# A change to a kernel

A Trainium2 kernel in raw Bass. Each change is traced through the code before it is run; then its result is given, and at the end why.

## The inputs

The reference program's inputs, by name, type and shape:

~~~text
dense_ctx: float32 [2048, 16]
ids: int32 [2048, 8]
tbl_0: float32 [1250, 1024]
tbl_1: float32 [1000, 1024]
tbl_2: float32 [1250, 1024]
tbl_3: float32 [12500, 1024]
tbl_4: float32 [1000, 1024]
tbl_5: float32 [1250, 1024]
tbl_6: float32 [12500, 1024]
tbl_7: float32 [1250, 1024]
W_top1: float32 [1040, 512]
b_top1: float32 [512]
W_top2: float32 [512, 256]
b_top2: float32 [256]
W_top3: float32 [256, 1]
L0_rec_Wn1: float32 [1024, 1024]
L0_rec_bn1: float32 [1024]
L0_rec_Wn2: float32 [1024, 1024]
L0_rec_bn2: float32 [1024]
L0_rec_Wa1: float32 [2048, 1024]
L0_rec_ba1: float32 [1024]
L0_rec_Wa2: float32 [1024, 1024]
L0_rec_ba2: float32 [1024]
L0_rec_Wo1: float32 [2048, 1024]
L0_rec_bo1: float32 [1024]
L0_rec_Wo2: float32 [1024, 1024]
L0_rec_bo2: float32 [1024]
L0_rec_not_idx: int32 [2]
L0_rec_and_pairs: int32 [2, 2]
L0_rec_or_pairs: int32 [1, 2]
~~~

## The kernel

This version passes the check below. Parts that the changes do not touch are left out, as marked.

~~~python
from contextlib import ExitStack
import numpy as np
import concourse.bass as bass
from concourse import mybir
B, F, H = 2048, 8, 1024
D, M1, M2 = 16, 512, 256
TABLE_ROWS = [1250, 1000, 1250, 12500, 1000, 1250, 12500, 1250]
TABLE_START = [sum(TABLE_ROWS[:f]) for f in range(F)]
ALL_ROWS = sum(TABLE_ROWS)
NOTS, AND_PAIRS, OR_PAIRS = 2, 2, 1
P = 128
KT = H // P
MT1, MT2 = M1 // P, M2 // P
BLOCK = 512
BLOCKS = B // BLOCK
RT = BLOCK // P
TILES = B // P
# ... lines 18 to 21 left out
C_PT = C_PX + SLOTS
# ... lines 23 to 30 stand in the diff
S_W3 = S_T2 + MT2
S_COLS = S_W3 + MT2
RING = 4
G_FOLD = 2 * KT
G_NOT = NOTS * 2 * KT
G_AND = AND_PAIRS * KT + MT1
G_OR = KT + 2 * MT1
G0_NOT = G_FOLD
G0_AND = G0_NOT + BLOCKS * G_NOT
G0_OR = G0_AND + BLOCKS * G_AND
R_NOT, R_AND, R_OR = NOTS * RT, 2 * AND_PAIRS * RT, 3 * RT
R0_NOT = RT
R0_AND = R0_NOT + BLOCKS * R_NOT + 2 * RT
R0_OR = R0_AND + BLOCKS * R_AND
T_OR = MT1 + MT2 + 1
T_STORES = 16 * (1 + BLOCKS * NOTS * RT // 2)
# ... lines 47 to 54 left out
U_N1, U_N2, U_FA, U_FO, U_WT, U_X, U_H, U_ALL, U_RA, U_RO, U_REM, U_JOB = 0, 1, 2, 3, 4, 5, 7, 9, 10, 11, 12, 13
# ... lines 56 to 59 left out
def build(nc, table, ids, fields, consts, smalls, bn2, wn1, wn2, pair_w, w2ta, w2to, wt1, wt1d,
          wt2, dense_t, out):
    fp32, fp16, i32 = mybir.dt.float32, mybir.dt.float16, mybir.dt.int32
    ALU, ACT, AX = mybir.AluOpType, mybir.ActivationFunctionType, mybir.AxisListType
    MAX = bass.bass_isa.ReduceOp.max
    ctx = ExitStack()
    with ctx:
        def sb(name, shape, dt=fp32):
            return ctx.enter_context(nc.sbuf_tensor(name, shape, dt))
        def sem(name):
            return ctx.enter_context(nc.semaphore(name))
        def dram(name, shape, dt=fp32):
            return nc.dram_tensor(name, shape, dt, kind="Internal").ap()
        t_rows = dram("t_rows", (NOTS * B, H))
        and_dram = dram("and_dram", (BLOCKS * P, MT1 * BLOCK))
        pair_split = dram("pair_split", (PAIR_SLICES, P, 2 * SLICE), fp16)
# ... lines 76 to 82 stand in the diff
        Fw = sb("Fw", [P, 2 * KT * M1], fp16)
        Wt = sb("Wt", [P, 2 * KT * M1], fp16)
        rows = sb("rows", [P, 2, H])
        acc = sb("acc", [P, MT1, BLOCK])
        tmp = sb("tmp", [P, 2, BLOCK])
        side = sb("side", [P, 2, BLOCK])
        cst = sb("cst", [P, K_COLS])
# ... lines 90 to 93 left out
        rem_w = sb("rem_w", [P, F + NOTS])
# ... lines 95 to 99 left out
        up = sb("up", [P, 16])
# ... lines 101 to 103 left out
        slice_max = sb("slice_max", [P, PAIR_SLICES])
        slice_down = sb("slice_down", [P, PAIR_SLICES])
        u_pair = sb("u_pair", [P, PAIR_SLICES])
# ... lines 107 to 113 stand in the diff
        Ts = Wt[:, :].rearrange("p (s h n) -> p s h n", s=KT // 2, h=2)
# ... lines 115 to 120 left out
        not_rows = as_rows(2).rearrange("p (s n) -> p s n", n=H)
        first_rows = [as_rows(3 - n // RT)[:, n % RT * H:(n % RT + 1) * H] for n in range(2 * RT)]
        job_in_f = as_rows(3)[:, 0:SLICE]
        job_out = as_rows(3)[:, SLICE:2 * SLICE].bitcast(fp16).rearrange("p (h n) -> p h n", h=2)
# ... lines 125 to 133 stand in the diff
        seen = [rows[:, 1, :], side_row]
# ... lines 135 to 141 stand in the diff
        fold_in = [sem(f"fold_in{s}") for s in range(RING)]
# ... lines 143 to 147 left out
        t_stored = [sem(f"t_stored{s}") for s in range(2)]
# ... lines 149 to 152 left out
        sp_holds = sem("sp_holds")
# ... lines 154 to 159 left out
        not_in = [sem(f"not_in{s}") for s in range(RT)]
# ... lines 161 to 163 left out
        row_in = [sem(f"row_in{s}") for s in range(2)]
        first_in = [sem(f"first_in{n}") for n in range(2 * RT)]
        wt_out, wt_back = sem("wt_out"), sem("wt_back")
        rem_stored = [sem(f"rem_stored{s}") for s in range(2)]
        rem_in, rem_t_in = sem("rem_in"), [sem(f"rem_t_in{j}") for j in range(NOTS)]
        rem_step, rem_summed = sem("rem_step"), sem("rem_summed")
        mm_full = sem("mm_full")
        act_freed = sem("act_freed")
        dve_freed = sem("dve_freed")
# ... lines 173 to 181 stand in the diff
        acc_step = sem("acc_step")
# ... lines 183 to 188 stand in the diff
                         fields.partition_broadcast(P)).then_inc(ints_in, 16)
            sp.dma_start(small[:, :], smalls).then_inc(smalls_in, 16)
            sp.dma_start(T32, wt1.rearrange("p (k n) -> p k n", k=KT)).then_inc(wt_in, 16)
            for n in range(G_FOLD):
                if n >= RING:
                    sp.wait_ge(mm_full, n - RING + 1)
                w = w2ta if n < KT else w2to
                sp.dma_start(fold_w[:, n % RING, :, :].rearrange("p k m -> p (k m)"), w[n % KT]).then_inc(fold_in[n % RING], 16)
                if n == 1:
                    sp.dma_start(W[:, 0:KT * 2 * H].bitcast(fp32), wn1).then_inc(wn1_in, 16)
                if n == RING:
# ... lines 200 to 206 stand in the diff
            sp.wait_ge(lo_done, IN_WT + KT // 2)
            sp.dma_start(wt_split, Wt[:, :]).then_inc(wt_out, 16)
            def job_load(i, c):
                sp.wait_ge(job_lo, i * 4 + (c + 1))
                sp.dma_start(job_in_f, pair_w[bass.ds(i * 4 + c, 1), :, :].rearrange("a p n -> (a p) n")).then_inc(job_read, 16)
# ... lines 212 to 215 left out
            def rem_store(i, t):
                sp.wait_ge(seen_done, i * SEEN + (1 + (t + 1) * F))
                sp.dma_start(rem_rows[bass.ds(i * BLOCK + t * P, P), :], rem_acc[:, t % 2, :]).then_inc(rem_stored[t % 2], 16)
            with sp.Fori(0, BLOCKS) as i:
                for j in range(NOTS):
                    job_load(i, 2 * j)
# ... lines 222 to 227 stand in the diff
                            job_store(i, 2 * j + 1)
                        g = G0_NOT + j * 2 * KT + KT + 2 * bt + 1
                        sp.wait_ge(act_freed, i * G_NOT + (g + 1))
                        sp.dma_start(t_rows[bass.ds(i * BLOCK + (j * B + bt * P), P), :],
                                     t_out[:, bt % 2, :]).then_inc(t_stored[bt % 2], 16)
                    rem_store(i, 2 * j + 1)
# ... lines 234 to 260 stand in the diff
                sp.wait_ge(tl_full, i * T_OR + 1)
                sp.wait_ge(y_out, i * 16 + 16)
# ... lines 263 to 270 stand in the diff
        @block.gpsimd
        def _(pool):
            def hold(what, value):
                pool.wait_ge(what, value)
                pool.sem_inc(pool_holds, 1)
# ... lines 276 to 278 left out
            def pair_row(tile, slot, buf, n, i=None, per=0):
                gather(rows[:, buf, :], table, ALL_ROWS - 1,
                       stage[:, tile // RT, tile % RT, C_PX + slot:C_PX + slot + 1]).then_inc(x_in[buf], 16)
# ... lines 282 to 296 left out
            with pool.Fori(0, BLOCKS) as i:
# ... lines 298 to 300 left out
                pool.tensor_copy(stage[:, 0, :, :], idx[:, bass.ds(i * RT, RT), :]).then_inc(staged, 1)
                pool.tensor_copy(stage[:, 1, :, :], idx[:, bass.ds(i * RT + RT, RT), :]).then_inc(staged, 1)
                hold(staged, i * 2 + 2)
                for j in range(NOTS):
                    asked = 5 + 3 * j
                    if j == 0:
                        hold(lo_done, IN_WT + KT // 2)
# ... lines 308 to 314 stand in the diff
                            if k == at:
# ... lines 316 to 320 left out
                        else:
                            hold(seen_done, i * SEEN + n)
                        gather(seen[n % 2], table, ALL_ROWS - 1,
                               stage[:, 0, t, C_ALL + f:C_ALL + f + 1]).then_inc(seen_in[n % 2], 16)
# ... lines 325 to 331 stand in the diff
                first_table(n)
            over_partitions(X_ALL, 1, 5 + 3 * NOTS * BLOCKS + 1)
            for s in range(2):
                hold(t_stored[s], T_STORES)
            for n in range(2 * RT):
                hold(first_in[n], 16)
                gather(first_rows[n], t_rows, NOTS * B - 1,
                       idx[:, n % RT, C_PT + n // RT:C_PT + n // RT + 1]).then_inc(first_in[n], 16)
# ... lines 340 to 351 stand in the diff
            used = BLOCKS * R_AND // 2
            with pool.Fori(0, BLOCKS) as i:
                for s in range(2):
                    hold(row_in[s], i * (16 * RT) + 16 * used)
                pool.tensor_copy(stage[:, 0, :, :], idx[:, bass.ds(i * RT, RT), :]).then_inc(staged, 1)
# ... lines 357 to 376 stand in the diff
                    if second_half and q == len(pairs) // 2:
                        second_half()
                    for pa, pb in ((0, 0), (0, 1), (1, 0)):
                        last = pe.matmul(bank, a(pa), b(pb), start=(n == 0), stop=(n == 3 * len(pairs) - 1))
                        n += 1
                return last
            for n in range(G_FOLD):
# ... lines 384 to 386 left out
                for k in range(KT):
                    last = pe.matmul(mm[:, n % RING, :], fold_w[:, n % RING, k, :], T32[:, k, :],
                                     start=(k == 0), stop=(k == KT - 1))
                last.then_inc(mm_full, 1)
            pe.wait_ge(bvec_ready, 1)
            for m in range(MT1):
                for k in range(KT):
                    last = pe.matmul(tl[:, 0, m:m + 1], T32[:, k, m * P:(m + 1) * P], bvec[:, k:k + 1],
# ... lines 395 to 407 stand in the diff
                        g = G0_NOT + j * 2 * KT + m
                        pe.wait_ge(act_freed, i * G_NOT + (g - RING + 1))
                        products(mm[:, g % RING, :],
                                 [(lambda h, k=k: W_not[:, m, h, k * P:(k + 1) * P],
                                   lambda h, k=k: X[:, j, h, k, :]) for k in range(KT)]).then_inc(mm_full, 1)
# ... lines 413 to 420 stand in the diff
                            g = G0_NOT + j * 2 * KT + KT + 2 * bt + nh
                            pe.wait_ge(act_freed, i * G_NOT + (g - RING + 1))
                            products(mm[:, g % RING, :],
                                     [(lambda h, k=k: Hb[:, h, k, bt * P:(bt + 1) * P],
                                       lambda h, k=k: W_not[:, KT + k, h, nh * HALF:(nh + 1) * HALF])
                                      for k in range(KT)]).then_inc(mm_full, 1)
            def pair_group(bank, m, s0, second_half=None):
                return products(mm[:, bank, :],
                                [(lambda h, k=k: W_pair[:, m, h, k * P:(k + 1) * P],
                                  lambda h, k=k: X[:, s0 + k // KT, h, k % KT, :]) for k in range(2 * KT)],
                                second_half)
            def top_group(bank, m, weights, x):
# ... lines 433 to 465 stand in the diff
                        pe.wait_ge(dve_freed, i * (2 * MT1) + (MT1 + m + 1))
# ... lines 467 to 477 stand in the diff
                pe.wait_ge(wt_back, 16)
                for m in range(MT1):
                    for q, (weights, x) in enumerate(((Ts, X[:, 2, :, :, :]), (Fs, Hb))):
# ... lines 481 to 487 left out
                        top_group(n % RING, m, weights, x).then_inc(mm_full, 1)
                        if q:
# ... lines 490 to 497 stand in the diff
                    for k in range(MT1):
                        last = pe.matmul(tl[:, m % 2, :], wt2s[:, k, m * P:(m + 1) * P], acc[:, k, :],
                                         start=(k == 0), stop=(k == MT1 - 1))
                    last.then_inc(tl_full, 1)
                pe.wait_ge(tl_freed, i * T_OR + (MT1 + MT2 + 1))
                for k in range(MT2):
                    last = pe.matmul(tl[0:1, 0, :], small[:, S_W3 + k:S_W3 + k + 1], tmp[:, k, :],
                                     start=(k == 0), stop=(k == MT2 - 1))
                last.then_inc(tl_full, 1)
# ... lines 507 to 518 stand in the diff
                A(dst, mm[:, n % RING, :], ACT.Copy).then_inc(act_freed, 1)
            def split_in_place(n, hi, whole, scale, ready):
# ... lines 521 to 523 left out
                A(copied[n % 2], whole, ACT.Copy).then_inc(copy_done, 1)
                act.wait_ge(copy_done, n + 1)
                A(hi, copied[n % 2], ACT.Copy, scale=up[:, scale:scale + 1]).then_inc(hi_done, 1)
            def slice_of(n):
# ... lines 528 to 530 left out
                src, c, base, ready = ((Fs, U_FA, IN_FA, 3) if n < IN_FO else
# ... lines 532 to 534 left out
            def split(n):
                hi, whole, scale, ready = slice_of(n)
# ... lines 537 to 543 left out
            for n in range(RING):
                split(IN_FA + n)
# ... lines 546 to 557 stand in the diff
                A(job_out[:, 0, :], job_in_f, ACT.Copy,
                  scale=up[:, U_JOB + c % 2:U_JOB + c % 2 + 1]).then_inc(job_hi, 1)
            with act.Fori(0, BLOCKS) as i:
                for j in range(NOTS):
                    for m in range(KT):
                        g = G0_NOT + j * 2 * KT + m
                        act.wait_ge(mm_full, i * G_NOT + (g + 1))
                        act.wait_ge(h_split, i * (NOTS * KT) + max(j * KT + m, 1))
                        for dst in (Hb[:, 0, m, :], tmp[:, m % 2, :]):
                            last = A(dst, mm[:, g % RING, :], ACT.Relu, bias=b_not[:, j, m:m + 1],
                                     scale=u[:, V_NOT1 + j:V_NOT1 + j + 1])
                        last.then_inc(act_freed, 1)
                        if m == 4:
# ... lines 571 to 595 stand in the diff
                        for dst in dsts:
# ... lines 597 to 604 stand in the diff
                    act.wait_ge(mm_full, i * G_AND + (g + 1))
                    A(acc[:, m, :], mm[:, g % RING, :], ACT.Copy,
                      scale=u[:, V_TOPA:V_TOPA + 1]).then_inc(act_freed, 1)
# ... lines 608 to 613 stand in the diff
            with act.Fori(0, BLOCKS) as i:
                for m in range(KT):
                    act.wait_ge(mm_full, i * G_OR + (G0_OR + m + 1))
# ... lines 617 to 619 left out
                    for dst in (Hb[:, 0, m, :], tmp[:, m % 2, :]):
                        last = A(dst, mm[:, m % RING, :], ACT.Relu, bias=b_pair[:, 1, m:m + 1],
# ... lines 622 to 631 stand in the diff
                    act.wait_ge(tl_full, i * T_OR + (1 + MT1 + m + 1))
                    A(tmp[:, m, :], tl[:, m % 2, :], ACT.Relu,
                      bias=small[:, S_T2 + m:S_T2 + m + 1]).then_inc(tl_freed, 1)
                act.wait_ge(tl_full, i * T_OR + (1 + T_OR))
                A(acc[0:1, 0, :], tl[0:1, 0, :], ACT.Copy).then_inc(y_ready, 1)
                act.wait_ge(y_ready, i + 2)
                act.sem_inc(tl_freed, 1)
        @block.vector
        def _(dve):
# ... lines 641 to 740 left out
            def col(t, c):
                return t[:, c:c + 1]
# ... lines 743 to 805 left out
            scale_from(U_FA, col(all_max, X_FA))
# ... lines 807 to 821 stand in the diff
            dve.wait_ge(max_known, 5)
            scale_from(U_FO, col(all_max, X_FO))
# ... lines 824 to 830 stand in the diff
                                   in1=small[:, S_T1:S_T1 + MT1], op0=ALU.mult, op1=ALU.add).then_inc(c1_ready, 1)
# ... lines 832 to 835 left out
            dve.wait_ge(wt_out, 16)
            def hidden_lo(m, count, i, per):
                dve.wait_ge(act_freed, i * per + count)
                V.tensor_tensor(Hb[:, 1, m, :], tmp[:, m % 2, :], Hb[:, 0, m, :], ALU.subtract).then_inc(h_split, 1)
# ... lines 840 to 854 left out
            with dve.Fori(0, BLOCKS) as i:
                for j in range(NOTS):
# ... lines 857 to 874 left out
                    for m in range(KT):
# ... lines 876 to 882 left out
                        if m in (0, 1, 3, 6):
                            t = (0, 1, 3, 6).index(m)
                            dve.wait_ge(not_in[t], i * (16 * NOTS) + 16 * (j + 2))
# ... lines 886 to 891 left out
                            slot_scales(1 - j, i, PER)
# ... lines 893 to 899 stand in the diff
                            g = G0_NOT + j * 2 * KT + KT + 2 * bt + nh
                            dve.wait_ge(mm_full, i * G_NOT + (g + 1))
# ... lines 902 to 907 stand in the diff
                        if bt == 1:
                            job_scale(2 * j + 1)
                        if bt:
# ... lines 911 to 918 left out
            dve.sem_inc(max_asked, 1)
            dve.wait_ge(max_known, 5 + 3 * NOTS * BLOCKS + 1)
            x_all = col(all_max, X_ALL)
# ... lines 922 to 928 stand in the diff
                step(V.tensor_scalar(bound, bound, x_all, float(2 * H), ALU.mult, ALU.mult))
                step(V.tensor_tensor(bound, bound, col(all_max, bias), ALU.add))
                step(V.tensor_scalar(bound, bound, float(pairs_n), None, ALU.mult))
# ... lines 932 to 937 left out
            for dst, a, b in ((V_TOPA, U_RA, U_FA), (V_TOPO, U_RO, U_FO), (V_TOPR, U_REM, U_WT)):
                step(V.tensor_tensor(col(u, dst), col(down, a), col(down, b), ALU.mult))
            dve.sem_inc(scaled, 1)
            with dve.Fori(0, BLOCKS) as i:
# ... lines 942 to 947 stand in the diff
                            t, p0 = tmp[:, m % 2, :], 3 * m
                            dve.wait_ge(act_freed, i * G_AND + (g + 1))
                            V.tensor_tensor(t, t, Hb[:, 0, m, :], ALU.add).then_inc(pair_step, 1)
                            dve.wait_ge(pair_step, i * (3 * KT) + (p0 + 1))
                            V.tensor_tensor(t, t, Hb[:, 1, m, :], ALU.add).then_inc(pair_step, 1)
                            dve.wait_ge(pair_step, i * (3 * KT) + (p0 + 2))
# ... lines 954 to 975 stand in the diff
                        n = 2 * m + q
                        dve.wait_ge(mm_full, i * G_OR + (G0_OR + KT + n + 1))
                        V.scalar_tensor_tensor(out=acc[:, m, :], in0=mm[:, n % RING, :], scalar=col(u, c),
                                               in1=acc[:, m, :], op0=ALU.mult, op1=ALU.add).then_inc(acc_step, 1)
# ... lines 980 to 993 stand in the diff
def by_partition(w):
    k, n = w.shape
    return np.ascontiguousarray(w.reshape(k // P, P, n).transpose(1, 0, 2)).reshape(P, k // P * n)
def kernel(**inputs):
    import concourse.bacc as bacc
    from concourse.bass_utils import run_bass_kernel_spmd
    a = {k: np.asarray(v) for k, v in inputs.items()}
    consts = np.zeros((P, K_COLS), np.float32)
    consts[:, K_FIELD:K_FIELD + F] = np.arange(F)
# ... lines 1003 to 1009 stand in the diff
# ... lines 1010 to 1035 left out
~~~

## The check

Each version is built for the chip and then run in the instruction-level simulator with its race detector on. The run must end, and the outputs must be finite and agree with the reference within bounds. A version can fail by a data race, a semaphore race, a deadlock, NaN or inf, wrong values, a read of memory that it has not written, or a refusal by the build. The simulator fills memory that was never written with NaN and refuses most reads of bytes that still belong to an earlier tile. The race detector takes semaphore waits and drains, with what follows from them, as order. Queue order serves between TensorE's matmuls and transposes, except in the row-tile case below; on another engine it does not order a compute instruction's write after an earlier compute instruction's read, whatever the distance. It also counts as data races, when nothing orders them, two engines on one PSUM bank and 32-partition quadrant, reads included; two matmuls from different row tiles of one tiling mode into one bank and quadrant; and two Pool instructions in which different Q7 cores both read or both write the same 16 partitions, the cores being counted from each operand's start partition. A wait on an engine's compute instruction covers its earlier compute instructions. Most reads of SBUF or PSUM bytes last written under another tensor's name are refused, padding included.

## Change 1, to the kernel above

~~~diff
--- before.py
+++ after.py
@@ -23,8 +23,8 @@
 C_ALL = C_PT + SLOTS
 COLS = C_ALL + F
 SKIP = 1 << 20
-K_FIELD, K_START, K_LAST, K_ROW, K_IDENT = 0, F, 2 * F, 3 * F, 3 * F + TILES
-K_COLS = K_IDENT + P
+K_FIELD, K_START, K_LAST, K_ROW = 0, F, 2 * F, 3 * F
+K_COLS = K_ROW + TILES
 S_N1, S_A1, S_O1, S_A2, S_O2 = 0, KT, 2 * KT, 3 * KT, 4 * KT
 S_T1 = 5 * KT
 S_T2 = S_T1 + MT1
@@ -76,7 +76,7 @@
         fo_split = dram("fo_split", (P, 2 * KT * M1), fp16)
         wt_split = dram("wt_split", (P, 2 * KT * M1), fp16)
         rem_rows = dram("rem_rows", (B, H))
-        token = dram("token", (7, P))
+        token = dram("token", (7, K_COLS))
         W = sb("W", [P, 16 * 2 * H], fp16)
         X = sb("X", [P, 4, 2, KT, BLOCK], fp16)
         Hb = sb("Hb", [P, 2, KT, BLOCK], fp16)
@@ -107,7 +107,7 @@
         b_not = sb("b_not", [P, NOTS, KT])
         b_pair = sb("b_pair", [P, 2, KT])
         field_run = sb("field_run", [P, 2])
-        ident = cst[:, K_IDENT:K_IDENT + P]
+        halves = sb("halves", [P, 2 * H], fp16)
         W_not = W[:, :].rearrange("p (s h n) -> p s h n", s=16, h=2)
         W_pair = W[:, :].rearrange("p (s h n) -> p s h n", s=KT, h=2)
         Fs = Fw[:, :].rearrange("p (s h n) -> p s h n", s=KT // 2, h=2)
@@ -125,9 +125,13 @@
         Fo32 = as_rows(3).rearrange("p (k n) -> p k n", k=KT)
         Fos = X[:, 3, :, :, :].rearrange("p h k n -> p (h k n)").rearrange("p (s h n) -> p s h n", s=KT // 2, h=2)
         rem_area = as_rows(3).rearrange("p (s n) -> p s n", n=H)
-        rem_sum, rem_t = rem_area[:, 0, :], [rem_area[:, 1 + j, :] for j in range(NOTS)]
+        rem_sum, rem_t = rem_area[:, 0, :], rem_area[:, 1, :]
         rem_acc = Wt[:, :].bitcast(fp32).rearrange("p (s n) -> p s n", n=H)
         wt2s = rem_area[:, 3, :].rearrange("p (k n) -> p k n", k=MT1)
+        pieces_first = acc[:, :, :].rearrange("p m n -> p (m n)").bitcast(fp16).rearrange("p (s n) -> p s n", n=2 * H)
+        first_halves = [pieces_first[:, s, :] for s in range(2)]
+        row_halves = [halves[:, :], rem_acc[:, 2, :].bitcast(fp16)]
+        or_halves = [halves[:, :], rem_area[:, 2, :].bitcast(fp16)]
         t_out = acc[:, :, :].rearrange("p m n -> p (m n)").rearrange("p (s n) -> p s n", n=H)
         bnb = rows[:, 0, :]
         side_row = side[:, :, :].rearrange("p a n -> p (a n)")
@@ -135,7 +139,6 @@
         copied = [rows[:, 1, :], side_row]
         wt1ds, dens = side[0:D, 0, :], side[0:D, 1, :]
         mm = ctx.enter_context(nc.psum_tensor("mm", [P, RING, BLOCK], fp32))
-        tp = ctx.enter_context(nc.psum_tensor("tp", [P, 2, BLOCK], fp32))
         tl = ctx.enter_context(nc.psum_tensor("tl", [P, 2, BLOCK], fp32))
         consts_in, smalls_in, ints_in = sem("consts_in"), sem("smalls_in"), sem("ints_in")
         bn2_in, wt_in = sem("bn2_in"), sem("wt_in")
@@ -173,9 +176,8 @@
         biased = sem("biased")
         h_split = sem("h_split")
         pair_step = sem("pair_step")
+        high, taken = sem("high"), sem("taken")
         turned = [sem("turned_a"), sem("turned_b")]
-        high = [sem("high_a"), sem("high_b")]
-        taken = [sem("taken_a"), sem("taken_b")]
         tl_full, tl_freed = sem("tl_full"), sem("tl_freed")
         h1_ready = sem("h1_ready")
         c1_ready, y_ready = sem("c1_ready"), sem("y_ready")
@@ -183,6 +185,10 @@
         block = ctx.enter_context(nc.Block())
         @block.sync
         def _(sp):
+            def turn(parts, r, slot, t, i=None, per=0):
+                sp.wait_ge(taken, (r if i is None else i * per + r) + 1)
+                sp.dma_start_transpose(X[:, slot, :, :, t * P:(t + 1) * P].rearrange("p h k b -> p (h k) b"),
+                                       parts[r % 2]).then_inc(turned[r % 2], 16)
             sp.dma_start(cst[:, :], consts).then_inc(consts_in, 16)
             sp.dma_start(scr[:, 0:TILES * F].bitcast(i32), ids).then_inc(ints_in, 16)
             sp.dma_start(scr[:, TILES * F:TILES * F + F].bitcast(i32),
@@ -200,7 +206,9 @@
                     sp.dma_start(W[:, KT * 2 * H:2 * KT * 2 * H].bitcast(fp32), wn2).then_inc(wn2_in, 16)
                     sp.dma_start(bnb, bn2.partition_broadcast(P)).then_inc(bn2_in, 16)
                     for q, s in enumerate(t_stored + [and_out, y_out, job_stored] + rem_stored):
-                        sp.dma_start(token[q:q + 1, :], consts[0:1, 0:P]).then_inc(s, 16)
+                        sp.dma_start(token[q:q + 1, :], consts[0:1, :]).then_inc(s, 16)
+            for t in range(RT):
+                turn(first_halves, t, 0, t)
             sp.wait_ge(lo_done, IN_FO + KT // 2)
             sp.dma_start(fo_split, X[:, 3, :, :, :].rearrange("p h k n -> p (h k n)")).then_inc(fo_out, 16)
             sp.wait_ge(fo_out, 16)
@@ -222,6 +230,9 @@
                     job_store(i, 2 * j)
                     job_load(i, 2 * j + 1)
                     for bt in range(RT):
+                        if bt < RT // 2:
+                            for t in (2 * bt, 2 * bt + 1):
+                                turn(row_halves, R0_NOT + j * RT + t, 1 - j, t, i, R_NOT)
                         if bt == 1:
                             rem_store(i, 2 * j)
                         if bt == 2:
@@ -234,27 +245,35 @@
             sp.wait_ge(job_stored, 16 * (1 + PAIR_SLICES))
             def pair_slice(m, q):
                 sp.dma_start(W_pair[:, m, :, :].rearrange("p h n -> p (h n)"), pair_split[q]).then_inc(slice_in[m], 16)
-            for m in range(KT):
-                if m == 2:
-                    for n in range(2 * RT):
-                        sp.wait_ge(first_in[n], 32)
+            for m in range(2):
+                sp.wait_ge(mm_full, G0_NOT + (BLOCKS - 1) * G_NOT + 2 * KT + 2 * m + 2)
+                pair_slice(m, m)
+            for n in range(2 * RT):
+                turn(row_halves, R0_AND - 2 * RT + n, n // RT, n % RT)
+            for m in range(2, KT):
                 sp.wait_ge(mm_full, (G0_NOT + (BLOCKS - 1) * G_NOT + 2 * KT + 2 * m + 2) if m < KT // 2 else G0_AND)
                 pair_slice(m, m)
+            with sp.Fori(0, BLOCKS) as i:
+                for n in range(R_AND):
+                    pair, m = n // (2 * RT), n % (2 * RT)
+                    turn(row_halves, R0_AND + n, 2 * (1 - pair) + m // RT, m % RT, i, R_AND)
             sp.wait_ge(wt_out, 16)
             for s in range(2):
-                sp.wait_ge(t_stored[s], T_STORES)
                 sp.wait_ge(rem_stored[s], R_STORES)
+                sp.wait_ge(turned[s], 8 * R0_OR)
             sp.dma_start(Wt[:, :], wt_split).then_inc(wt_back, 16)
             for m in range(KT):
                 sp.wait_ge(mm_full, G0_AND + (BLOCKS - 1) * G_AND + KT + m + 1)
                 pair_slice(m, KT + m)
             sp.wait_ge(mm_full, G0_OR - MT1)
             def rem_load(i, t):
-                sp.wait_ge(turned[1], i * R_OR + (R0_OR - 2 * RT if t == 0 else R0_OR + t))
+                sp.wait_ge(taken, i * R_OR + (R0_OR - 2 * RT if t == 0 else R0_OR + t))
                 sp.dma_start(rem_sum, rem_rows[bass.ds(i * BLOCK + t * P, P), :]).then_inc(rem_in, 16)
                 sp.wait_ge(rem_summed, i * RT + (t + 1))
                 for j in range(NOTS):
-                    sp.dma_start(rem_t[j], t_rows[bass.ds(i * BLOCK + (j * B + t * P), P), :]).then_inc(rem_t_in[j], 16)
+                    if j:
+                        sp.wait_ge(rem_step, i * (NOTS * RT) + (NOTS * t + j))
+                    sp.dma_start(rem_t, t_rows[bass.ds(i * BLOCK + (j * B + t * P), P), :]).then_inc(rem_t_in[j], 16)
             with sp.Fori(0, BLOCKS) as i:
                 rem_load(i, 0)
                 sp.wait_ge(and_out, 16 * (1 + BLOCKS))
@@ -263,8 +282,12 @@
                 sp.sem_inc(sp_holds, 1)
                 sp.dma_start(dens, dense_t[:, bass.ds(i * BLOCK, BLOCK)]).then_inc(dense_in, 16)
                 sp.dma_start(acc[:, :, :].rearrange("p m n -> p (m n)"), and_dram[bass.ds(i * P, P), :]).then_inc(and_in, 16)
-                for t in range(1, RT):
-                    rem_load(i, t)
+                for t in range(RT):
+                    turn(or_halves, R0_OR + t, 2, t, i, R_OR)
+                    if t + 1 < RT:
+                        rem_load(i, t + 1)
+                for n in range(2 * RT):
+                    turn(or_halves, R0_OR + RT + n, n // RT, n % RT, i, R_OR)
                 sp.wait_ge(y_ready, i + 2)
                 sp.dma_start(out.rearrange("b o -> o b")[:, bass.ds(i * BLOCK, BLOCK)], acc[0:1, 0, :]).then_inc(y_out, 16)
             sp.wait_ge(y_out, 16 * (1 + BLOCKS))
@@ -308,7 +331,7 @@
                     for k in range(SEEN // NOTS):
                         if k == 2:
                             for t in range(RT):
-                                hold(turned[1], i * R_NOT + (j * RT + t + 1))
+                                hold(taken, i * R_NOT + (j * RT + t + 1))
                                 gather(not_rows[:, t, :], table, ALL_ROWS - 1,
                                        stage[:, j, t, C_NOT + 1 - j:C_NOT + 2 - j]).then_inc(not_in[t], 16)
                         for q, (at, c) in enumerate(((4, X_JOB), (7, X_ROW + 1 - j), (8, X_JOB + 1))):
@@ -325,7 +348,7 @@
             hold(job_stored, 16 * (1 + PAIR_SLICES))
             def first_table(n):
                 if n >= RT:
-                    hold(turned[1], R0_AND - 4 * RT + n + 1)
+                    hold(taken, R0_AND - 4 * RT + n + 1)
                 gather(first_rows[n], table, ALL_ROWS - 1,
                        idx[:, n % RT, C_PX + n // RT:C_PX + n // RT + 1]).then_inc(first_in[n], 16)
             for n in range(RT):
@@ -340,12 +363,12 @@
                 if n < RT:
                     first_table(RT + n)
             with pool.Fori(0, BLOCKS) as i:
-                hold(turned[1], i * R_AND + R0_AND)
+                hold(taken, i * R_AND + R0_AND)
                 pool.tensor_copy(stage[:, 0, :, :], idx[:, bass.ds(i * RT, RT), :]).then_inc(staged, 1)
                 pool.tensor_copy(stage[:, 1, :, :], idx[:, bass.ds(i * RT + RT, RT), :]).then_inc(staged, 1)
                 hold(staged, i * 2 + (2 * BLOCKS + 2))
                 for n in range(R_AND):
-                    hold(turned[1], i * R_AND + (R0_AND + n - 1))
+                    hold(taken, i * R_AND + (R0_AND + n - 1))
                     pair = 1 - n // (2 * RT)
                     pair_row((1 - pair) * RT + n % RT, 2 * pair + n // RT % 2, n % 2,
                              n // 2, i, 16 * R_AND // 2)
@@ -357,20 +380,15 @@
                 pool.tensor_copy(stage[:, 1, :, :], idx[:, bass.ds(i * RT + RT, RT), :]).then_inc(staged, 1)
                 hold(staged, i * 2 + (4 * BLOCKS + 2))
                 for n in range(2 * RT):
-                    hold(turned[1], i * R_OR + (R0_OR + (RT if n > 1 else 0) + n - 1))
+                    hold(taken, i * R_OR + (R0_OR + (RT if n > 1 else 0) + n - 1))
                     pair_row(RT + n % RT, 2 * AND_PAIRS + n // RT, n % 2, used + n // 2, i, 16 * RT)
         @block.tensor
         def _(pe):
             pe.wait_ge(consts_in, 16)
             pe.wait_ge(wt_in, 16)
-            def turn(src, r, i=None, per=0):
-                for h in range(2):
-                    if i is not None or r:
-                        pe.wait_ge(taken[h], r if i is None else i * per + r)
-                    for k in range(KT // 2):
-                        kk = h * (KT // 2) + k
-                        last = pe.transpose(tp[:, h, k * P:(k + 1) * P], src[:, kk * P:(kk + 1) * P], ident)
-                    last.then_inc(turned[h], 1)
+            def rows_turned(r, i=None, per=0):
+                for q in range(2):
+                    pe.wait_ge(turned[q], 8 * r if i is None else i * (8 * per) + 8 * r)
             def products(bank, pairs, second_half=None):
                 n = 0
                 for q, (a, b) in enumerate(pairs):
@@ -395,13 +413,9 @@
                                      start=(k == 0), stop=(k == KT - 1))
                 if m == MT1 - 1:
                     last.then_inc(tl_full, 1)
-                if m < RT:
-                    pe.wait_ge(not_in[m], 16)
-                    turn(not_rows[:, m, :], m)
             with pe.Fori(0, BLOCKS) as i:
                 for j in range(NOTS):
-                    for h in range(2):
-                        pe.wait_ge(taken[h], i * R_NOT + (R0_NOT + j * RT))
+                    rows_turned(R0_NOT + j * RT, i, R_NOT)
                     if j == 0:
                         pe.wait_ge(lo_done, IN_N2)
                     for m in range(KT):
@@ -413,8 +427,6 @@
                     if j == 0:
                         pe.wait_ge(lo_done, IN_N2 + KT)
                     for bt in range(RT):
-                        pe.wait_ge(not_in[bt], i * (16 * NOTS) + 16 * (j + 2))
-                        turn(not_rows[:, bt, :], R0_NOT + j * RT + bt, i, R_NOT)
                         if bt == 0:
                             pe.wait_ge(h_split, i * (NOTS * KT) + (j * KT + KT + 1))
                         for nh in range(2):
@@ -433,33 +445,26 @@
                 return products(mm[:, bank, :],
                                 [(lambda h, k=k: weights[:, k // 2, h, (k % 2) * M1 + m * P:(k % 2) * M1 + (m + 1) * P],
                                   lambda h, k=k: x[:, h, k, :]) for k in range(KT)])
-            for n in range(2 * RT):
-                pe.wait_ge(first_in[n], 32)
-                turn(first_rows[n], R0_AND - 2 * RT + n)
             with pe.Fori(0, BLOCKS) as i:
                 for pair in range(AND_PAIRS):
                     def vectors_whole():
-                        for h in range(2):
-                            pe.wait_ge(taken[h], i * R_AND + (R0_AND + pair * 2 * RT))
+                        rows_turned(R0_AND + pair * 2 * RT, i, R_AND)
+                    rows_turned(R0_AND + pair * 2 * RT - RT, i, R_AND)
                     for m in range(KT):
                         g = G0_AND + pair * KT + m
                         pe.wait_ge(slice_in[m], 16)
                         pe.wait_ge(act_freed, i * G_AND + (g - RING + 1))
                         pair_group(g % RING, m, 2 * pair, None if m else vectors_whole).then_inc(mm_full, 1)
-                        n = pair * 2 * RT + m
-                        pe.wait_ge(row_in[n % 2], i * (16 * R_AND // 2) + 16 * (n // 2 + 1))
-                        turn(rows[:, n % 2, :], R0_AND + n, i, R_AND)
                 pe.wait_ge(h_split, i * (2 * KT) + (SPLIT_NOT + 2 * KT))
                 for m in range(MT1):
                     g = G0_AND + AND_PAIRS * KT + m
                     pe.wait_ge(act_freed, i * G_AND + (g - RING + 1))
                     top_group(g % RING, m, Fs, Hb).then_inc(mm_full, 1)
-            used = BLOCKS * R_AND // 2
             pe.wait_ge(act_freed, G0_OR)
             with pe.Fori(0, BLOCKS) as i:
                 def vectors_whole():
-                    for h in range(2):
-                        pe.wait_ge(taken[h], i * R_OR + R0_OR)
+                    rows_turned(R0_OR, i, R_OR)
+                rows_turned(R0_OR - RT, i, R_OR)
                 for m in range(KT):
                     pe.wait_ge(slice_in[m], 32)
                     if m < RING:
@@ -467,11 +472,7 @@
                     else:
                         pe.wait_ge(act_freed, i * KT + (G0_OR + m - RING + 1))
                     pair_group(m % RING, m, 0, None if m else vectors_whole).then_inc(mm_full, 1)
-                    if m % 2:
-                        pe.wait_ge(rem_summed, i * RT + (m // 2 + 2))
-                        turn(rem_sum, R0_OR + m // 2, i, R_OR)
-                for h in range(2):
-                    pe.wait_ge(taken[h], i * R_OR + (R0_OR + RT))
+                rows_turned(R0_OR + RT, i, R_OR)
                 pe.wait_ge(dense_in, i * 16 + 16)
                 pe.wait_ge(top_in, 32)
                 pe.wait_ge(fo_in, 16)
@@ -490,8 +491,6 @@
                             pe.wait_ge(tl_freed, i * T_OR + max(m, 1))
                             pe.matmul(tl[:, m % 2, :], wt1ds[:, m * P:(m + 1) * P], dens,
                                       start=True, stop=True).then_inc(tl_full, 1)
-                        pe.wait_ge(row_in[n % 2], i * (16 * RT) + 16 * (used + n // 2 + 1))
-                        turn(rows[:, n % 2, :], R0_OR + RT + n, i, R_OR)
                 pe.wait_ge(h1_ready, i * MT1 + MT1)
                 for m in range(MT2):
                     pe.wait_ge(tl_freed, i * T_OR + (MT1 + m))
@@ -507,12 +506,10 @@
         @block.scalar
         def _(act):
             A = nc.scalar.activation
-            def take(r, slot, t, scale, i=None, per=0):
-                for h in range(2):
-                    act.wait_ge(turned[h], (r if i is None else i * per + r) + 1)
-                    A(X[:, slot, 0, h * KT // 2:(h + 1) * KT // 2, t * P:(t + 1) * P],
-                      tp[:, h, :].rearrange("p (k b) -> p k b", k=KT // 2),
-                      ACT.Copy, scale=up[:, scale:scale + 1]).then_inc(high[h], 1)
+            def take(parts, r, src, scale, i=None, per=0):
+                if i is not None or r >= 2:
+                    act.wait_ge(turned[r % 2], 16 * (r // 2) if i is None else i * (8 * per) + 16 * (r // 2))
+                A(parts[r % 2][:, 0:H], src, ACT.Copy, scale=up[:, scale:scale + 1]).then_inc(high, 1)
             def fold_out(n):
                 act.wait_ge(mm_full, n + 1)
                 dst = F32[:, n, :] if n < KT else Fo32[:, n - KT, :]
@@ -546,12 +543,14 @@
                 fold_out(RING + KT + n)
             act.wait_ge(slot_scaled, 1)
             for t in range(RT):
-                take(t, 0, t, U_X)
+                act.wait_ge(not_in[t], 16)
+                take(first_halves, t, not_rows[:, t, :], U_X)
                 split(IN_FO + t)
             act.wait_ge(tl_full, 1)
             for n in range(IN_WT, IN_WT + KT // 2):
                 split(n)
             act.wait_ge(fo_out, 16)
+            act.wait_ge(wt_out, 16)
             def job(i, c):
                 act.wait_ge(job_scaled, i * 4 + (c + 1))
                 act.wait_ge(job_stored, i * 64 + 16 * (c + 1))
@@ -571,25 +570,32 @@
                             job(i, 2 * j)
                     act.wait_ge(slot_scaled, i * NOTS + (j + 2))
                     for bt in range(RT):
-                        take(R0_NOT + j * RT + bt, 1 - j, bt, U_X + 1 - j, i, R_NOT)
                         act.wait_ge(t_stored[bt % 2], i * (16 * NOTS * RT // 2) + 16 * (1 + j * RT // 2 + bt // 2))
                         for nh in range(2):
                             g = G0_NOT + j * 2 * KT + KT + 2 * bt + nh
                             act.wait_ge(biased, i * (NOTS * KT) + (j * KT + 2 * bt + nh + 1))
                             A(t_out[:, bt % 2, nh * HALF:(nh + 1) * HALF], mm[:, g % RING, :],
                               ACT.Tanh).then_inc(act_freed, 1)
+                            t = 2 * bt + nh
+                            if t < RT:
+                                act.wait_ge(not_in[t], i * (16 * NOTS) + 16 * (j + 2))
+                                take(row_halves, R0_NOT + j * RT + t, not_rows[:, t, :], U_X + 1 - j, i, R_NOT)
                         if bt == 1:
                             job(i, 2 * j + 1)
             for s in range(2):
                 act.wait_ge(t_stored[s], T_STORES)
             act.wait_ge(scaled, 6)
             for n in range(2 * RT):
-                take(R0_AND - 2 * RT + n, n // RT, n % RT, U_ALL)
+                act.wait_ge(first_in[n], 32)
+                take(row_halves, R0_AND - 2 * RT + n, first_rows[n], U_ALL)
             act.wait_ge(scaled, 7)
             with act.Fori(0, BLOCKS) as i:
                 for pair in range(AND_PAIRS):
                     for m in range(KT):
                         g = G0_AND + pair * KT + m
+                        n = pair * 2 * RT + m
+                        act.wait_ge(row_in[n % 2], i * (16 * R_AND // 2) + 16 * (n // 2 + 1))
+                        take(row_halves, R0_AND + n, rows[:, n % 2, :], U_ALL, i, R_AND)
                         act.wait_ge(mm_full, i * G_AND + (g + 1))
                         act.wait_ge(h_split, i * (2 * KT) + (SPLIT_NOT + pair * KT + m - 1))
                         dsts = ((Hb[:, 0, m, :],) if pair == 0 else ()) + (tmp[:, m % 2, :],)
@@ -597,8 +603,6 @@
                             last = A(dst, mm[:, g % RING, :], ACT.Relu, bias=b_pair[:, 0, m:m + 1],
                                      scale=u_pair[:, m:m + 1])
                         last.then_inc(act_freed, 1)
-                        n = pair * 2 * RT + m
-                        take(R0_AND + n, 2 * (1 - pair) + m // RT, m % RT, U_ALL, i, R_AND)
                 act.wait_ge(and_out, i * 16 + 16)
                 for m in range(MT1):
                     g = G0_AND + AND_PAIRS * KT + m
@@ -608,6 +612,7 @@
                 act.wait_ge(act_freed, i * G_AND + (G0_AND + G_AND))
                 act.dma_start(and_dram[bass.ds(i * P, P), :],
                               acc[:, :, :].rearrange("p m n -> p (m n)")).then_inc(and_out, 16)
+            used = BLOCKS * R_AND // 2
             act.dma_start(Fw[:, :], fo_split).then_inc(fo_in, 16)
             act.dma_start(wt2s, wt2.rearrange("p (k n) -> p k n", k=MT1)).then_inc(top_in, 16)
             act.dma_start(wt1ds, wt1d).then_inc(top_in, 16)
@@ -622,10 +627,12 @@
                                  scale=u_pair[:, KT + m:KT + m + 1])
                     last.then_inc(act_freed, 1)
                     if m % 2:
-                        take(R0_OR + m // 2, 2, m // 2, U_REM, i, R_OR)
+                        act.wait_ge(rem_summed, i * RT + (m // 2 + 2))
+                        take(or_halves, R0_OR + m // 2, rem_sum, U_REM, i, R_OR)
                 for m in range(MT1):
                     for n in (2 * m, 2 * m + 1):
-                        take(R0_OR + RT + n, n // RT, n % RT, U_ALL, i, R_OR)
+                        act.wait_ge(row_in[n % 2], i * (16 * RT) + 16 * (used + n // 2 + 1))
+                        take(or_halves, R0_OR + RT + n, rows[:, n % 2, :], U_ALL, i, R_OR)
                     act.wait_ge(tl_freed, i * T_OR + (m + 2))
                     A(acc[:, m, :], acc[:, m, :], ACT.Relu, bias=c1[:, m:m + 1]).then_inc(h1_ready, 1)
                 for m in range(MT2):
@@ -807,15 +814,10 @@
             dve.sem_inc(scaled, 1)
             for n in range(KT // 2):
                 lo_in_place(IN_FA + n, Fs[:, n, :, :])
-            def take(r, slot, t, scale, i=None, per=0):
-                for h in range(2):
-                    half = slice(h * KT // 2, (h + 1) * KT // 2)
-                    dve.wait_ge(high[h], (r if i is None else i * per + r) + 1)
-                    V.scalar_tensor_tensor(out=X[:, slot, 1, half, t * P:(t + 1) * P],
-                                           in0=tp[:, h, :].rearrange("p (k b) -> p k b", k=KT // 2),
-                                           scalar=col(up, scale),
-                                           in1=X[:, slot, 0, half, t * P:(t + 1) * P],
-                                           op0=ALU.mult, op1=ALU.subtract).then_inc(taken[h], 1)
+            def take(parts, r, src, scale, i=None, per=0):
+                dve.wait_ge(high, (r if i is None else i * per + r) + 1)
+                V.scalar_tensor_tensor(out=parts[r % 2][:, H:2 * H], in0=src, scalar=col(up, scale),
+                                       in1=parts[r % 2][:, 0:H], op0=ALU.mult, op1=ALU.subtract).then_inc(taken, 1)
             dve.wait_ge(act_freed, G_FOLD)
             sized(X_FO, f32_slices(Fos, range(KT // 2)))
             ask()
@@ -824,7 +826,7 @@
             scale_from(U_WT, col(all_max, X_WT))
             dve.sem_inc(scaled, 2)
             for t in range(RT):
-                take(t, 0, t, U_X)
+                take(first_halves, t, not_rows[:, t, :], U_X)
                 lo_in_place(IN_FO + t, Fos[:, t, :, :])
             dve.wait_ge(tl_full, 1)
             V.scalar_tensor_tensor(out=c1[:, :], in0=tl[:, 0, 0:MT1], scalar=invc[:, 0:1],
@@ -893,7 +895,6 @@
                         if m < SEEN_FIRST:
                             see(i, j * (SEEN // NOTS) + m)
                     for bt in range(RT):
-                        take(R0_NOT + j * RT + bt, 1 - j, bt, U_X + 1 - j, i, R_NOT)
                         if bt == 2:
                             job_rest(2 * j + 1)
                         for nh in range(2):
@@ -902,6 +903,9 @@
                             V.scalar_tensor_tensor(out=mm[:, g % RING, :], in0=mm[:, g % RING, :],
                                                    scalar=col(u, V_NOT2 + j), in1=bnb[:, nh * HALF:(nh + 1) * HALF],
                                                    op0=ALU.mult, op1=ALU.add).then_inc(biased, 1)
+                            t = 2 * bt + nh
+                            if t < RT:
+                                take(row_halves, R0_NOT + j * RT + t, not_rows[:, t, :], U_X + 1 - j, i, R_NOT)
                             see(i, j * (SEEN // NOTS) + SEEN_FIRST + 2 * bt + nh + max(bt - 1, 0))
                         if bt == 0:
                             job_max(2 * j + 1)
@@ -922,7 +926,7 @@
             scale_from(U_ALL, x_all)
             dve.sem_inc(scaled, 1)
             for n in range(2 * RT):
-                take(R0_AND - 2 * RT + n, n // RT, n % RT, U_ALL)
+                take(row_halves, R0_AND - 2 * RT + n, first_rows[n], U_ALL)
             for c, bias, k, pairs_n, s in ((U_RA, X_BA1, 0, AND_PAIRS, S_A1), (U_RO, X_BO1, 1, OR_PAIRS, S_O1)):
                 bound = col(rowmax, 0)
                 step(V.tensor_reduce(bound, slice_max[:, k * KT:(k + 1) * KT], AX.X, ALU.max))
@@ -942,6 +946,8 @@
                 for pair in range(AND_PAIRS):
                     for m in range(KT):
                         g = G0_AND + pair * KT + m
+                        n = pair * 2 * RT + m
+                        take(row_halves, R0_AND + n, rows[:, n % 2, :], U_ALL, i, R_AND)
                         if pair == 0:
                             hidden_lo(m, g + 1, i, G_AND)
                         else:
@@ -954,22 +960,19 @@
                             V.tensor_copy(Hb[:, 0, m, :], t).then_inc(pair_step, 1)
                             dve.wait_ge(pair_step, i * (3 * KT) + (p0 + 3))
                             V.tensor_tensor(Hb[:, 1, m, :], t, Hb[:, 0, m, :], ALU.subtract).then_inc(h_split, 1)
-                        take(R0_AND + pair * 2 * RT + m, 2 * (1 - pair) + m // RT, m % RT, U_ALL, i, R_AND)
             dve.wait_ge(c1_ready, 1)
             with dve.Fori(0, BLOCKS) as i:
                 for m in range(KT):
                     hidden_lo(m, G0_OR + m + 1, i, KT)
-                    if m % 2 == 0:
-                        t = m // 2
-                        dve.wait_ge(rem_in, i * (16 * RT) + 16 * (t + 1))
-                        for j in range(NOTS):
-                            dve.wait_ge(rem_t_in[j], i * (16 * RT) + 16 * (t + 1))
-                            V.scalar_tensor_tensor(out=rem_sum, in0=rem_t[j], scalar=col(rem_w, F + j), in1=rem_sum,
-                                                   op0=ALU.mult, op1=ALU.add).then_inc(rem_step, 1)
-                            dve.wait_ge(rem_step, i * (NOTS * RT) + (NOTS * t + j + 1))
+                    t, j = m // 2, m % 2
+                    dve.wait_ge(rem_in, i * (16 * RT) + 16 * (t + 1))
+                    dve.wait_ge(rem_t_in[j], i * (16 * RT) + 16 * (t + 1))
+                    V.scalar_tensor_tensor(out=rem_sum, in0=rem_t, scalar=col(rem_w, F + j), in1=rem_sum,
+                                           op0=ALU.mult, op1=ALU.add).then_inc(rem_step, 1)
+                    dve.wait_ge(rem_step, i * (NOTS * RT) + (NOTS * t + j + 1))
+                    if j:
                         dve.sem_inc(rem_summed, 1)
-                    else:
-                        take(R0_OR + m // 2, 2, m // 2, U_REM, i, R_OR)
+                        take(or_halves, R0_OR + t, rem_sum, U_REM, i, R_OR)
                 dve.wait_ge(and_in, i * 16 + 16)
                 for m in range(MT1):
                     for q, c in enumerate((V_TOPR, V_TOPO)):
@@ -980,14 +983,14 @@
                         dve.wait_ge(acc_step, i * (3 * MT1) + (3 * m + q + 1))
                         dve.sem_inc(dve_freed, 1)
                         if q == 0:
-                            take(R0_OR + RT + n, n // RT, n % RT, U_ALL, i, R_OR)
+                            take(or_halves, R0_OR + RT + n, rows[:, n % 2, :], U_ALL, i, R_OR)
                     dve.wait_ge(tl_full, i * T_OR + (1 + m + 1))
                     V.scalar_tensor_tensor(out=acc[:, m, :], in0=acc[:, m, :], scalar=invc[:, 0:1],
                                            in1=tl[:, m % 2, :], op0=ALU.mult, op1=ALU.add).then_inc(acc_step, 1)
                     dve.wait_ge(acc_step, i * (3 * MT1) + (3 * m + 3))
                     dve.sem_inc(tl_freed, 1)
                     n = 2 * m + 1
-                    take(R0_OR + RT + n, n // RT, n % RT, U_ALL, i, R_OR)
+                    take(or_halves, R0_OR + RT + n, rows[:, n % 2, :], U_ALL, i, R_OR)
 def weight_slices(w):
     k, m = w.shape
     return np.ascontiguousarray(w.reshape(k // P, P, m // P, P).transpose(2, 1, 0, 3)).reshape(m // P, P, k)
@@ -1003,7 +1006,6 @@
     consts[:, K_START:K_START + F] = TABLE_START
     consts[:, K_LAST:K_LAST + F] = [n - 1 for n in TABLE_ROWS]
     consts[:, K_ROW:K_ROW + TILES] = np.arange(B).reshape(TILES, P).T
-    consts[:, K_IDENT:] = np.eye(P)
     w_top1, w_z = a["W_top1"], a["W_top1"][:H]
     names = ["L0_rec_bn1", "L0_rec_ba1", "L0_rec_bo1", "L0_rec_ba2", "L0_rec_bo2", "b_top1", "b_top2"]
     smalls = [a[n].reshape(-1, P).T for n in names] + [a["W_top3"].reshape(MT2, P).T]
~~~

### Trace

1. The diff in order.
- Constants: `K_IDENT` goes, `K_COLS` becomes 24 + 16 = 40, and `token` becomes (7, 40).
- Buffers: `halves` is new (4096 B per partition). `first_halves` lies in `acc`. `row_halves` is `halves` and `rem_acc` row 2 (Wt). `or_halves` is `halves` and row 2 of X slot 3. `rem_t` becomes one row. PSUM `tp` goes.
- Semaphores: `high` and `taken` become single, and `turned` now counts DMAs by parity of r.
- sync: `turn` issues a DMA transpose at startup and in the NOT, AND and OR phases; `rem_load` is reordered; the Wt reload gets new waits.
- gpsimd: holds move from `turned[1]` to `taken`.
- tensor: transposes go and `rows_turned` arrives.
- scalar and vector: `take` writes row halves, at moved positions.

2. Numbers: RT=4, R_NOT=8, R_AND=16, R_OR=12, R0_NOT=4, R0_AND=4+32+8=44, R0_OR=44+64=108. Every offset and period is even, so the parity of r is fixed at each site. `rows_turned(r)` waits for 8r on both semaphores. At r=40 that is 320 = 20·16, and twenty rows of each parity precede it. At r=108 it is 864 = 54·16.

3. Can two DMAs fill one `turned` semaphore together? Turn r waits `taken` ≥ r+1. Vector's take r waits `high` ≥ r+1, and scalar's take r waits `turned[r % 2]` ≥ 16·(r//2), so turn r-2 has its full sixteen. For r=0 and 1 nothing precedes. In block i, `i * (8 * per)` adds 16·per/2. Each semaphore has at most one DMA in flight, so partial increments cannot satisfy a wait early.

4. Half buffers. Scalar writes `[:, 0:H]`, vector reads it and writes `[:, H:2 * H]`, and the DMA reads both. The next write of that buffer waits for the DMA, and vector's next write follows `high`. All 2048 elements are written before each DMA read.

5. Transpose operands. The source is [128, 2048] fp16 in SBUF. The destination is X viewed as [128, 16, 128]; h stride 8·512 and k stride 512 merge into (h k). The dtype is two-byte, there are 128 partitions, the destination is SBUF, starts are multiples of 32 B, and the issuer is SP, as the Trainium skill's DMA page requires. It also warns that two transposing streams corrupt each other; only SP transposes here, and the gathers shown are plain.

6. Startup. `first_halves` covers acc's 8192 B. Could the first Tanh overwrite it during a DMA read? PE runs `rows_turned(R0_NOT)`, needing 32 on each semaphore, then matmuls; scalar's Tanh waits `biased`, which follows `mm_full`. That path orders it. Turns write X slot 0 after scalar's `fold_out` calls, so all 16 folds are complete. Whether omitted startup code uses acc as scratch is not visible.

7. Wt row 2. Its first write is r=5, in the NOT loop. The added `act.wait_ge(wt_out, 16)` puts it after the store of Wt. SP reaches `wt_split` once scalar and vector have split WT, neither of which needs a later turn, so no cycle forms. `rem_store` uses rows 0 and 1 only. The reload waits `turned[s]` ≥ 864, covering the last AND turn.

8. NOT, i=0, j=0: turns write slot 1, r=4..7. Vector takes t=0 at (bt 0, nh 0), after a second-layer `mm_full`, so earlier first-layer reads of slot 1 have finished. SP issues t=0 and 1 before waiting for bt 0's `act_freed`, and t=2 and 3 at bt 1. Scalar's take t=2 needs turn t=0, already issued ahead of the blocking store. At j=1, r=8 needs turn r=6, also issued. The pool's `hold(taken, i * R_NOT + (j * RT + t + 1))` names exactly the row content being replaced: i=3, j=1, t=3 asks for 32, meaning r=31 was read.

9. NOT to AND. The removed `first_in` waits before slice 2 are replaced by eight turns, each reached through scalar's `act.wait_ge(first_in[n], 32)`. `first_table(4)` waits 33, the take of r=32 from the same row. The first eight turns write slots 0 and 1; the takes follow the last NOT loop. AND turn n=0 writes slot 2 over `first_rows`, but `taken` ≥ 45 means both readers of those rows finished.

10. AND. During pair 0 turns fill slots 2 and 3; during pair 1 they fill slots 0 and 1. Does pair 1's first turn overtake PE reads of slot 0? Scalar's take n=8 comes after its wait for `mm_full` of pair 0, m=7, so all eight groups have finished. In the next block n=0 follows pair 1 and the top groups. PE at pair 1, m=0 needs r<48 for slot 2, then r<52 at `vectors_whole`; the takes for m ≤ 7 need only `mm_full` through m=6. No cycle. The pool overwrites `rows[:, n % 2, :]` after `taken` ≥ R0_AND+n-1, precisely the take of n-2.

11. Removed `t_stored` waits on SP before `t_rows` is read. Scalar waits both `T_STORES` before r=36, then `high`, `taken` and SP's later turns carry that order. The read is still ordered.

12. OR, one `rem_t`. For t=0, j=0 arrives and vector's m=0 step gives `rem_step` 1; SP waits 1, then loads j=1. Vector's m=1 waits `rem_t_in[1]` ≥ 16, steps to 2 and raises `rem_summed`. At t=1 the load waits `taken` ≥ 109; t=3 asks 111, then `rem_step` 7. Block 1, t=0 waits 12+100=112, the take of block 0's fourth remainder row. SP's new wait on m=0 depends on PE, whose 864 was met before SP entered the loop; `dens` is not needed until after the pair groups. In later blocks all twelve previous turns were issued before `y_ready`.

13. OR, remaining turns. Scalar takes n=0..7 after all eight pair-group waits, so slots 0 and 1 are free. Slot 2 turns begin at m=1, after the previous block's top reads. Vector takes 2m after q=0 and 2m+1 after freeing tl, matching scalar's `tl_freed` wait m+2. In slot 3, rows 0, 1, 2 and 3 are `rem_sum`, `rem_t`, the half buffer and `wt2s`: no overlap. Pool n=2 waits 113, the take of r=112.

14. Space. W 65536, X 65536, Hb, Fw and Wt 49152, rows and acc 16384, tmp and side 8192, halves 4096, cst 160: 209056 B against about 212,800. That leaves about 3,750 B for `idx`, `stage`, `small`, the [P,16]-sized tiles and perhaps `scr`. Several of those declarations are left out, so the total cannot be formed. Net growth is 4096 - 512 = 3584 B. The question stays open and is the main build risk.

15. Weighing. No printed access lacks an order, and the counts agree on first, middle and last trips. The riskiest new access is the SP transpose reading a half buffer that scalar rewrites two rows later; `act.wait_ge(turned[r % 2], ...)` closes it. What remains are unseen users of acc or Wt row 2, and the SBUF total. The forecast is a pass, with a build refusal for space as the chief alternative.

Verdict before the run: it passes the check (chance of passing: 69 in 100).

### Result

The version failed with a semaphore race.

~~~text
SemaphoreRace: The program ends on core 0 but no engine of the core is ordered after these semaphore increments. Wait for each on core 0 before the program ends (a plain Pool drain also waits for Pool's own DMAs):
  semaphore $182 turned_a: SP (I-602) (incremented it to 1248)
  semaphore $183 turned_b: SP (I-606) (incremented it to 1248)
~~~

## Trying a fix

The message says that two SP instructions raise `turned_a` and `turned_b` to 1248 and that no engine is ordered after those increments when the program ends. Turns number R0_OR + BLOCKS * R_OR = 108 + 48 = 156, so each parity gets 78 DMAs, or 1248. The last pair is n=6 and n=7 of the added `for n in range(2 * RT):` loop in SP's OR block. Their waiters would be a later `take` or `rows_turned` of a next block. In block 3 scalar's last take waits only for r-2, or 1232, and PE's last wait is 8 * 112 + 3 * 96 = 1184. A repair can wait for 1248 on both semaphores before the end. SP's tail, beside the final `y_out` wait, serves: all turns are issued by then and nothing in the loops is held back.

~~~diff
--- before.py
+++ after.py
@@ -292,4 +292,6 @@
                 sp.dma_start(out.rearrange("b o -> o b")[:, bass.ds(i * BLOCK, BLOCK)], acc[0:1, 0, :]).then_inc(y_out, 16)
             sp.wait_ge(y_out, 16 * (1 + BLOCKS))
+            for s in range(2):
+                sp.wait_ge(turned[s], 8 * (R0_OR + BLOCKS * R_OR))
         @block.gpsimd
         def _(pool):
~~~

Each wait asks for 8 * 156 = 1248, exactly what 78 DMAs of that parity supply, so it can be met and orders SP after the increments named. It stands after SP's last loop, where every turn has been issued, so no cycle can form and no memory is added. The build got past the space question already. What remains is a value error or another fault reported only after this one; the message names just these two semaphores. Chance of passing: 92 in 100.

The patched version passed the check.

The run confirms the diagnosis: with the two waits at SP's tail the check passes, though the patched version was not run on a chip. The patch cures the fault, because SP now stays until both last transposes have landed. It adds no other order, and it keeps every overlap and every part of the change. No other printed place shows the same slip.

## Why change 1 failed

The rule comes from the message: some engine must be ordered after every DMA's semaphore increment before the program ends. The Trainium skill's DMA page makes the full count the sign that the data has landed, so the added waits are real completion waits.

In the original kernel `turned` was raised by TensorE, and scalar's take waited for each row, the last included.

The two final transposes fill X slot 1 for a block that never comes, so the output does not use them. Whether a transfer or increment that outlives the program harms a chip is left open here.

The trace in hindsight. Step 3 is true as far as it goes, but it stopped at the wait for the turn two rows earlier: "so turn r-2 has its full sixteen." It showed that no two DMAs fill one semaphore together. It never asked who waits for the final turn of each parity, which has no r+2.

Step 4's "The next write of that buffer waits for the DMA" assumes that a next write exists.

Step 13 went through the last OR turns but checked slots, rows and the order of the takes. Step 15 then claimed that "the counts agree on first, middle and last trips", though no step compared a final wait with a final total.

The printed lines sufficed: the largest waits on `turned` in block 3 fall short of the total, and SP's closing wait in the failing version names only `y_out`.

The counts of step 2, on which the total in the patched version rests, hold.

To carry over. When a change turns engine work into DMAs whose waits trail by a buffer depth or serve a next block, compute each DMA semaphore's final total and find an engine wait for that value before the program ends. For DMAs that Pool itself issues, the message also accepts a plain Pool drain.
